# A change to a kernel

A Trainium2 kernel in raw Bass. Each change is traced through the code before it is run; then its result is given, and at the end why.

## The inputs

From the reference program:

~~~python
kernel_name = 'mk_adj_preln_d1_adj_r2_df2ebb'
_drawn_inputs = setup_inputs
def setup_inputs(seed: int=0):
    np.random.seed(seed)
    _w = jnp.asarray
    def _rec_inputs():
        import jax
        import jax.numpy as jnp
        _gk = jax.random.key(seed)
        x = -0.0001538 + 1 * jax.random.normal(jax.random.fold_in(_gk, 1), (32, 256, 384), jnp.float32)
        _a = jax.random.bernoulli(jax.random.fold_in(_gk, 2), 0.0625, (32, 256, 256))
        _a = jnp.logical_or(_a, jnp.eye(256, dtype=bool))
        adj = _a
        return (x, adj)
    x, adj = _rec_inputs()
    def _L0_gnn_setup():
        import jax, jax.numpy as jnp
        import numpy as np
        B, S, H = (4, 1024, 384)
        NUM_HEADS = 6
        HEAD_SIZE = H // NUM_HEADS
        NEG = -9000000000000000.0
        def _heads(x):
            b, s, _ = x.shape
            return x.reshape(b, s, NUM_HEADS, HEAD_SIZE).transpose(0, 2, 1, 3)
        key = jax.random.key(seed)
        ks = jax.random.split(key, 10)
        seq_inputs = jax.random.normal(ks[0], (B, S, H), dtype=jnp.float32)
        gm = jax.random.randint(ks[1], (B, S, S), 0, 2) > 0
        graph_mask = gm | jnp.eye(S, dtype=bool)[None]
        sc = 1.0 / np.sqrt(H)
        Wq = jax.random.normal(ks[2], (H, H), dtype=jnp.float32) * sc
        bq = jnp.zeros((H,), dtype=jnp.float32)
        Wk = jax.random.normal(ks[3], (H, H), dtype=jnp.float32) * sc
        bk = jnp.zeros((H,), dtype=jnp.float32)
        Wv = jax.random.normal(ks[4], (H, H), dtype=jnp.float32) * sc
        bv = jnp.zeros((H,), dtype=jnp.float32)
        Wf = jax.random.normal(ks[5], (H, H), dtype=jnp.float32) * sc
        bf = jnp.zeros((H,), dtype=jnp.float32)
        return {'seq_inputs': seq_inputs, 'Wq': Wq, 'bq': bq, 'Wk': Wk, 'bk': bk, 'Wv': Wv, 'bv': bv, 'Wf': Wf, 'bf': bf, 'graph_mask': graph_mask}
    _L0_gnn_all = _L0_gnn_setup()
    _L0_gnn_in = {k: v for k, v in _L0_gnn_all.items() if k in ('Wq', 'bq', 'Wk', 'bk', 'Wv', 'bv', 'Wf', 'bf')}
    del _L0_gnn_all
    return {'x': x, 'adj': adj, 'L0_gnn_Wq': _L0_gnn_in['Wq'], 'L0_gnn_bq': _L0_gnn_in['bq'], 'L0_gnn_Wk': _L0_gnn_in['Wk'], 'L0_gnn_bk': _L0_gnn_in['bk'], 'L0_gnn_Wv': _L0_gnn_in['Wv'], 'L0_gnn_bv': _L0_gnn_in['bv'], 'L0_gnn_Wf': _L0_gnn_in['Wf'], 'L0_gnn_bf': _L0_gnn_in['bf']}
def setup_inputs(seed=0):
    import zlib
    import numpy as np
    out = dict(_drawn_inputs(seed))
    spreads = {'L0_gnn_bq': (0.0, 0.8),
     'L0_gnn_bk': (0.0, 0.8),
     'L0_gnn_bv': (0.0, 0.1),
     'L0_gnn_bf': (0.0, 0.1)}
    factors = {}
    for name, (base, spread) in spreads.items():
        noise = np.random.default_rng([zlib.crc32(name.encode()), seed]).standard_normal(out[name].shape)
        drawn = base * np.exp(spread * noise) if base else spread * noise
        out[name] = jnp.asarray(drawn.astype(out[name].dtype))
    for name, factor in factors.items():
        out[name] = (out[name] * factor).astype(out[name].dtype)
    return out
~~~

## The kernel

This version passes the check below. Parts that the changes do not touch are left out, as marked.

~~~python
import math
from contextlib import ExitStack
import concourse.bass as bass
from concourse import mybir
F32 = mybir.dt.float32
F16 = mybir.dt.float16
I32 = mybir.dt.int32
# ... lines 8 to 14 stand in the diff
NEG = -9000000000000000.0
H_SCALE = 2.0 ** 10
P_SCALE = 2.0 ** 14
P_RAISE = math.log(P_SCALE)
PE_UNITS = (0, 3)
# ... lines 20 to 27 stand in the diff
    B, S, H = x.shape
    D = H // HEADS
    C = H // P
    QT = S // P
    V1 = D + 1
# ... lines 33 to 35 left out
    assert D * 2 == P and QT == 2 and C == 3 and B % 2 == 0
    ctx = ExitStack()
    with ctx:
        def sb(name, shape, dt):
            return ctx.enter_context(nc.sbuf_tensor(name, shape, dt))
        def bank(name):
            return ctx.enter_context(nc.psum_tensor(name, [P, 512], F32))
        def sem(name):
            return ctx.enter_context(nc.semaphore(name))
        w_raw = sb("w_raw", [P, 4, C, H], F32)
        w_hi = sb("w_hi", [P, 4, C, H], F16)
        w_lo = sb("w_lo", [P, 4, C, H], F16)
        qk_bias = sb("qk_bias", [P, 2, C], F32)
        qk_bias_s = sb("qk_bias_s", [P, 2, C], F32)
        bv_col = sb("bv_col", [P, C], F32)
        bv_wide = sb("bv_wide", [P, C, P], F32)
        bf_row = sb("bf_row", [1, H], F32)
        ones_row = sb("ones_row", [1, P], F32)
        bf_full = sb("bf_full", [P, H], F32)
        zeros = sb("zeros", [P, P], F32)
# ... lines 56 to 68 stand in the diff
        qkv_ratio = sb("qkv_ratio", [P, 3], F32)
        logit_product = sb("logit_product", [P, 2], F32)
        logit_unscale = sb("logit_unscale", [P, 1], F32)
        mask_scale = sb("mask_scale", [P, 1], F32)
        out_unscale = sb("out_unscale", [P, 1], F32)
        x_in = [sb(f"x_in{p}", [P, QT, H], F32) for p in range(RING)]
        adj_in = [sb(f"adj_in{p}", [P, QT, S], adj.dtype) for p in range(2)]
        residual = [sb(f"residual{p}", [P, QT, H], F32) for p in range(RING)]
# ... lines 77 to 82 left out
        normed = sb("normed", [P, QT, H], F32)
# ... lines 84 to 89 left out
        v_lo = [sb(f"v_lo{p}", [P, QT, HEADS, D], F16) for p in range(2)]
# ... lines 91 to 97 left out
        context = [sb(f"context{t}", [P, HEADS, D], F32) for t in range(QT)]
        ct_hi = [sb(f"ct_hi{t}", [P, C, P], F16) for t in range(QT)]
        ct_lo = [sb(f"ct_lo{t}", [P, C, P], F16) for t in range(QT)]
        result = [sb(f"result{t}", [P, H], F32) for t in range(QT)]
        score_bank = [bank("scores0"), bank("scores1")]
        pt_bank = bank("probs_t")
        ctx_bank = bank("ctx")
        ring = [bank(f"ring{n}") for n in range(4)]
        R_HT = ring[0:2]
        R_QK = [ring[0], ring[3], ring[2]]
        R_V = [ring[3], ring[2]]
        R_CT = [ring[1], ring[0]]
        R_OUT = [ring[1], ring[3]]
        ctx_ps = ctx_bank[:, 0:HEADS * V1].rearrange("p (h d) -> p h d", h=HEADS)
        w_in = [sem(f"w_in{n}") for n in range(4)]
        small_in = sem("small_in")
        x_loaded = [sem(f"x_loaded{p}") for p in range(RING)]
        adj_loaded = [sem(f"adj_loaded{p}") for p in range(2)]
        heads_placed = [sem(f"heads_placed{j}") for j in range(C)]
        p_placed = [sem(f"p_placed{u}") for u in range(UNITS)]
        out_stored = [sem(f"out_stored{t}") for t in range(QT)]
        zeros_placed = sem("zeros_placed")
# ... lines 120 to 129 stand in the diff
        bf_ready = sem("bf_ready")
        ones_ready = sem("ones_ready")
        passed = sem("passed")
        moments = sem("moments")
# ... lines 134 to 136 left out
        mask_ready = sem("mask_ready")
# ... lines 138 to 147 left out
        v_lo_ready = sem("v_lo_ready")
# ... lines 149 to 165 left out
        class Batch:
            def __init__(self, i, k):
                self.i, self.k, self.parity, self.slot = i, k, k % 2, k % RING
            def __add__(self, n):
                return Batch(self.i, self.k + n)
            def exists(self):
                return not isinstance(self.i, int) or 0 <= self.k < B
            def index(self):
                return self.i * RING + self.k
            def count(self, per, extra=0):
                assert isinstance(self.i, int) or self.k * per + extra > 0
                return self.i * (RING * per) + (self.k * per + extra)
            def dma_count(self, buffers):
                return self.i * (16 * RING // buffers) + (self.k // buffers + 1) * 16
        def wait(eng, s, value):
            if not isinstance(value, int) or value > 0:
                eng.wait_ge(s, value)
        FIRST_IN_LOOP = 3
        TURNS = (B - 8) // RING
        assert B % RING == 0 and TURNS > 0
# ... lines 186 to 196 stand in the diff
                    cycle(Batch(i, FIRST_IN_LOOP + n))
            for k in range(FIRST_IN_LOOP + RING * TURNS, B + 2):
                cycle(Batch(0, k))
        def nth_dma(u):
# ... lines 201 to 213 left out
        def _(sp):
            def load_x(b):
                sp.dma_start(x_in[b.slot][:], x_v[b.index()]).then_inc(x_loaded[b.slot], 16)
            def load_adj(b):
                sp.dma_start(adj_in[b.parity][:], adj_v[b.index()]).then_inc(adj_loaded[b.parity], 16)
            def store(b, t):
                wait(sp, result_ready, b.count(2, t + 1))
                alone(sp)
                sp.dma_start(out_v[b.index(), t], result[t][:]).then_inc(out_stored[t], 16)
            def place_heads(b, j):
                wait(sp, qk_hi_ready, b.count(C, j + 1))
                wait(sp, qk_lo_ready, b.count(C, j + 1))
                alone(sp)
                for a in range(2):
                    own = slice(D * a, D * a + D)
                    other = slice(D - D * a, 2 * D - D * a)
                    dst, src = heads[b.parity][:, 2 * j + a], split[j]
                    sp.dma_start(dst[own], src[own, 1:4]).then_inc(heads_placed[j], 16)
                    sp.dma_start(dst[other, 0:2], src[own, 0:3:2]).then_inc(heads_placed[j], 16)
            def transpose_probs(b, u):
                if u in PE_UNITS:
                    return
                wait(sp, p_lo_ready, b.count(len(DMA_UNITS), nth_dma(u)))
                alone(sp)
                sp.dma_start_transpose(p_cols[u][:].rearrange("p w a s q -> p (w a s) q"),
# ... lines 239 to 260 stand in the diff
                    place_heads(b, 2)
                if before:
                    transpose_probs(b + -1, 4)
                if (b + -2).exists():
# ... lines 265 to 267 left out
                if here:
                    transpose_probs(b, 0)
                if (b + -2).exists():
                    store(b + -2, 1)
                if here and (b + 4).exists():
                    wait(sp, residual_ready, b.count(2, 2))
                    alone(sp)
                    load_x(b + 4)
                if here:
                    transpose_probs(b, 1)
                if front:
                    place_heads(b + 1, 0)
                if here:
                    transpose_probs(b, 2)
                if front:
                    place_heads(b + 1, 1)
                if (b + 3).exists() and front:
                    wait(sp, mask_ready, (b + 1).count(2, 2))
# ... lines 286 to 290 left out
            for t in range(QT):
                sp.wait_ge(out_stored[t], 16 * (B + 1))
        @block.gpsimd
        def _(pool):
            def normalise(b):
                wait(pool, var_ready, b.count(2, 2))
                pool.tensor_tensor(rstd[:], var_s[:], half[:], ALU.pow).then_inc(rstd_ready, 1)
                pool.wait_ge(rstd_ready, b.count(1, 1))
                wait(pool, ht_ready, b.count(2, 0))
                alone(pool)
                for t in range(QT):
                    pool.tensor_scalar(normed[:, t], x_in[b.slot][:, t], neg_mean[:, t:t + 1],
                                       rstd[:, t:t + 1], ALU.add, ALU.mult).then_inc(norm_ready, 1)
            def make_mask(b):
                wait(pool, adj_loaded[b.parity], b.dma_count(2))
                wait(pool, logits_ready, (b + -1).count(2 * UNITS, 0))
                alone(pool)
                for t in range(QT):
                    pool.tensor_scalar(mask[b.parity][:, t], adj_in[b.parity][:, t], -1.0,
                                       mask_scale[:, 0:1], ALU.add, ALU.mult).then_inc(mask_ready, 1)
            def split_lo(b, j):
                wait(pool, qk_hi_ready, b.count(C, j + 1))
                pool.tensor_tensor(split[j][:, 0:4:3, :], qk32[j][:], split[j][:, 1:3, :],
                                   ALU.subtract).then_inc(qk_lo_ready, 1)
            def add_bias(b):
                wait(pool, x_loaded[b.slot], b.dma_count(RING))
                if (b + -RING).exists():
                    wait(pool, result_ready, (b + -RING).count(2, 2))
                for t in range(QT):
                    pool.tensor_tensor(residual[b.slot][:, t], x_in[b.slot][:, t], bf_full[:],
                                       ALU.add).then_inc(residual_ready, 1)
# ... lines 322 to 327 left out
            pool.memset(ident[:], 0.0).then_inc(pool_const, 1)
            pool.memset(half[:], -0.5).then_inc(pool_const, 1)
            pool.memset(ones_row[:], 1.0).then_inc(pool_const, 1)
            pool.memset(p_raise[:], P_RAISE).then_inc(pool_const, 1)
            pool.wait_ge(pool_const, 4)
# ... lines 333 to 344 stand in the diff
                    normalise(b + 2)
                if here:
                    probs_lo(b, 0)
                if front:
                    make_mask(b + 1)
                if here:
                    probs_lo(b, 1)
                if front:
                    split_lo(b + 1, 0)
                if here:
# ... lines 355 to 364 stand in the diff
                    add_bias(b + 1)
                if here:
                    probs_lo(b, 4)
                if front:
                    split_lo(b + 1, 2)
            cycles(pool, cycle)
        @block.scalar
        def _(act):
            def exps(b, u):
                if u < 3:
                    if (b + -1).exists():
# ... lines 376 to 383 left out
                for a in range(2):
                    act.activation(probs[u % 3][:, a], logits[u % 3][:, a], ACT.Exp,
                                   bias=raised[u % 3][:, a:a + 1], scale=-1.0).then_inc(probs_ready, 1)
            def probs_hi(b, u):
                if u in PE_UNITS:
                    wait(act, pt_ready, b.count(len(PE_UNITS), nth_pe(u)))
                    act.activation(p_cols[u][:, 0].rearrange("p a s q -> p (a s q)"), pt_bank[:],
                                   ACT.Copy).then_inc(pt_hi_ready, 1)
                    return
                wait(act, probs_ready, b.count(2 * UNITS, 2 * u + 2))
                act.activation(p_rows[u][:, 0], probs[u % 3][:], ACT.Copy).then_inc(p_hi_ready, 1)
            def h_hi_part(b):
                for n, (c0, c1, src) in enumerate(((0, 2, R_HT[0]), (2, 3, R_HT[1]))):
                    wait(act, ht_ready, b.count(2, n + 1))
                    act.activation(h_hi[b.parity][:, c0:c1].rearrange("p c s -> p (c s)"),
                                   src[:, 0:(c1 - c0) * S], ACT.Relu).then_inc(h_hi_ready, 1)
            def qk_full(b, j):
                wait(act, qk_ready, b.count(C, j + 1))
                for n in range(2):
                    act.activation(qk32[j][:, n], R_QK[j][:, n * S:(n + 1) * S], ACT.Identity,
                                   bias=qk_bias_s[:, n, j:j + 1], scale=qkv_ratio[:, n:n + 1])\
                       .then_inc(qk32_ready, 1)
            def v_hi_part(b, t):
                wait(act, v_ready, b.count(2, t + 1))
                act.activation(v_hi[b.parity][:, t, :, 0:D], R_V[t][:, 0:H].rearrange("p (h d) -> p h d", d=D),
                               ACT.Copy, scale=qkv_ratio[:, 2:3]).then_inc(v_hi_ready, 1)
            def context_hi(b, t):
                wait(act, ct_ready, b.count(2, t + 1))
                act.activation(ct_hi[t][:].rearrange("p c q -> p (c q)"), R_CT[t][:, 0:H],
                               ACT.Copy).then_inc(ct_hi_ready, 1)
# ... lines 414 to 442 stand in the diff
                    probs_hi(b, 0)
                if front:
                    qk_full(b + 1, 0)
                if here:
# ... lines 447 to 449 left out
                if here:
                    exps(b, 2)
                if front:
                    qk_full(b + 1, 1)
# ... lines 454 to 467 stand in the diff
                    context_hi(b + -1, 1)
                if here:
                    exps(b, 5)
                if front:
                    v_hi_part(b + 1, 0)
            cycles(act, cycle)
        @block.vector
        def _(dve):
            chain = [0]
            def step(*instructions):
                for i in instructions:
                    i.then_inc(dve_chain, 1)
                chain[0] += len(instructions)
                dve.wait_ge(dve_chain, chain[0])
            def mask_and_max(b, u):
                t, j = u // C, u % C
                wait(dve, scores_ready, b.count(UNITS, u + 1))
                if u == 0:
                    wait(dve, mask_ready, b.count(2, 2))
                wait(dve, probs_ready, b.count(2 * UNITS, 2 * u - 4))
                alone(dve)
                for a in range(2):
                    dve.tensor_tensor_reduce(
                        out=logits[u % 3][:, a], in0=score_bank[u % 2][:, a * S:(a + 1) * S],
                        in1=mask[b.parity][:, t], scale=logit_unscale[:, 0:1], scalar=FAR,
                        op0=ALU.add, op1=ALU.min, accum_out=least[u % 3][:, a:a + 1]).then_inc(logits_ready, 1)
# ... lines 494 to 507 left out
            def qk_hi_part(b, j):
                wait(dve, qk32_ready, b.count(2 * C, 2 * j + 2))
                dve.tensor_copy(split[j][:, 1:3], qk32[j][:]).then_inc(qk_hi_ready, 1)
            def v_lo_part(b, t):
                wait(dve, v_hi_ready, b.count(2, t + 1))
                dve.scalar_tensor_tensor(
                    out=v_lo[b.parity][:, t], in0=R_V[t][:, 0:H].rearrange("p (h d) -> p h d", d=D),
                    scalar=qkv_ratio[:, 2:3], in1=v_hi[b.parity][:, t, :, 0:D],
                    op0=ALU.mult, op1=ALU.subtract).then_inc(v_lo_ready, 1)
            def divide(b, t):
                wait(dve, ctx_ready, b.count(UNITS, C * (t + 1)))
                dve.reciprocal(inv_sum[t][:], ctx_ps[:, :, D]).then_inc(inv_ready, 1)
                dve.wait_ge(inv_ready, b.count(2, t + 1))
                dve.tensor_tensor(context[t][:], ctx_ps[:, :, 0:D],
                                  inv_sum[t][:].unsqueeze(2).to_broadcast([P, HEADS, D]),
                                  ALU.mult).then_inc(context_ready, 1)
# ... lines 524 to 528 left out
            def finish(b, t):
# ... lines 530 to 532 left out
                dve.scalar_tensor_tensor(out=result[t][:], in0=R_OUT[t][:, 0:H], scalar=out_unscale[:, 0:1],
                                         in1=residual[b.slot][:, t], op0=ALU.mult,
                                         op1=ALU.add).then_inc(result_ready, 1)
            def layer_stats(b, parts):
                if 0 in parts:
                    wait(dve, x_loaded[b.slot], b.dma_count(RING))
                for t in parts:
                    dve.bn_stats(out=stats[:, t], in_=x_in[b.slot][:, t]).then_inc(moments, 1)
                if 1 not in parts:
                    return
                for t in range(QT):
                    dve.wait_ge(moments, b.count(4, t + 1))
                    alone(dve)
                    dve.bn_aggr(out=mean_var[:, t], in_=stats[:, t]).then_inc(moments, 1)
                dve.wait_ge(moments, b.count(4, 4))
                wait(dve, norm_ready, b.count(2, 0))
                dve.tensor_scalar(var_s[:], mean_var[:, :, 1], EPS, H_SCALE ** -2, ALU.add,
                                  ALU.mult).then_inc(var_ready, 1)
                dve.tensor_scalar(neg_mean[:], mean_var[:, :, 0], -1.0, None,
                                  ALU.mult).then_inc(var_ready, 1)
            def weight_peak(n, out):
# ... lines 554 to 565 stand in the diff
                    out=w_lo[:, n, :, cols], in0=w_raw[:, n, :, cols], scalar=w_scale(n),
                    in1=w_hi[:, n, :, cols], op0=ALU.mult, op1=ALU.subtract).then_inc(w_lo_ready, 1)
# ... lines 568 to 638 stand in the diff
                    qk_hi_part(b + 1, 0)
                if here:
# ... lines 641 to 648 stand in the diff
                    divide(b + -1, 1)
                if front:
# ... lines 651 to 663 stand in the diff
                    layer_stats(b + 3, (1,))
# ... lines 665 to 671 stand in the diff
                    finish(b + -1, 0)
                    context_lo(b + -1, 1)
                if front:
                    v_lo_part(b + 1, 0)
            cycles(dve, cycle)
        @block.tensor
        def _(pe):
            def three(out_ap, a_hi, a_lo, m_hi, m_lo, first, last):
                pe.matmul(out_ap, a_hi, m_hi, start=first, stop=False)
                pe.matmul(out_ap, a_hi, m_lo, start=False, stop=False)
                return pe.matmul(out_ap, a_lo, m_hi, start=False, stop=last)
            def transpose_h(b):
                for t in range(QT):
                    wait(pe, norm_ready, b.count(2, t + 1))
                for n, (c0, c1, dst) in enumerate(((0, 2, R_HT[0]), (2, 3, R_HT[1]))):
                    if (b + -3).exists():
# ... lines 688 to 691 left out
                    for c in range(c0, c1):
                        for t in range(QT):
                            o = (c - c0) * S + t * P
                            mm = pe.transpose(dst[:, o:o + P], normed[:, t, c * P:(c + 1) * P], ident[:])
                    mm.then_inc(ht_ready, 1)
            def project_qk(b, j, parts=(0, 1)):
                if j == 0:
# ... lines 699 to 709 stand in the diff
                                   h_hi[b.parity][:, c], h_lo[b.parity][:, c], c == 0, c == C - 1)
                if 1 in parts:
# ... lines 712 to 718 stand in the diff
                for c in chunks:
                    tok = slice(t * P, (t + 1) * P)
                    mm = three(R_V[t][:, 0:H], h_hi[b.parity][:, c, tok], h_lo[b.parity][:, c, tok],
                               w_hi[:, 2, c], w_lo[:, 2, c], c == 0, c == C - 1)
                if C - 1 in chunks:
                    mm.then_inc(v_ready, 1)
            def scores(b, u):
# ... lines 726 to 729 left out
                for a in range(2):
# ... lines 731 to 734 left out
                    mm = pe.matmul(o, q, h[:, 2], start=False, stop=True)
                mm.then_inc(scores_ready, 1)
            def transpose_probs(b, u):
                wait(pe, pt_lo_ready, b.count(len(PE_UNITS), nth_pe(u) - 1))
                for a in range(2):
                    wait(pe, probs_ready, b.count(2 * UNITS, 2 * u + a + 1))
                    for s in range(QT):
                        o = (a * QT + s) * P
                        mm = pe.transpose(pt_bank[:, o:o + P], probs[u % 3][:, a, s * P:(s + 1) * P], ident[:])
                mm.then_inc(pt_ready, 1)
            def apply_probs(b, u):
# ... lines 746 to 750 left out
                if u == 0:
                    wait(pe, v_lo_ready, b.count(2, 2))
                if j == 0:
                    wait(pe, context_ready, b.count(2, t))
                for a in range(2):
                    h = 2 * j + a
                    for s in range(QT):
# ... lines 758 to 760 left out
                        pe.matmul(ctx_ps[:, h, 0:D], hi, vl, start=False, stop=False)
                        mm = pe.matmul(ctx_ps[:, h], lo, vh, start=False, stop=(s == QT - 1))
                mm.then_inc(ctx_ready, 1)
            def transpose_context(b, t):
                wait(pe, context_ready, b.count(2, t + 1))
                if t == 0 and (b + -1).exists():
                    wait(pe, result_ready, (b + -1).count(2, 1))
                if t == 1 and (b + 2).exists():
                    wait(pe, qk32_ready, (b + 2).count(2 * C, 2))
                for c in range(C):
                    mm = pe.transpose(R_CT[t][:, c * P:(c + 1) * P],
                                      context[t][:, 2 * c:2 * c + 2].rearrange("p h d -> p (h d)"), ident[:])
                mm.then_inc(ct_ready, 1)
            def project_out(b, t):
                wait(pe, ct_lo_ready, b.count(2, t + 1))
                if t == 1 and (b + 2).exists():
                    wait(pe, v_lo_ready, (b + 2).count(2, 1))
                for c in range(C):
                    mm = three(R_OUT[t][:, 0:H], ct_hi[t][:, c], ct_lo[t][:, c],
                               w_hi[:, 3, c], w_lo[:, 3, c], c == 0, c == C - 1)
                mm.then_inc(out_ready, 1)
# ... lines 782 to 789 stand in the diff
            pe.wait_ge(w_in[3], 16)
# ... lines 791 to 799 stand in the diff
                    if u < LAG:
                        if before:
                            apply_probs(b + -1, UNITS - LAG + u)
                    elif here:
                        apply_probs(b, u - LAG)
# ... lines 805 to 812 stand in the diff
                if front:
                    project_qk(b + 1, 0)
                attend(2)
                if before:
# ... lines 817 to 822 stand in the diff
                if b.k == 0:
# ... lines 824 to 830 stand in the diff
                    project_v(b + 1, 0, (0,))
                attend(5)
                if before:
                    transpose_context(b + -1, 1)
                if front:
                    project_v(b + 1, 0, (1, 2))
                    project_v(b + 1, 1)
# ... lines 838 to 856 left out
~~~

## The check

Each version is built for the chip and then run in the instruction-level simulator with its race detector on. The run must end, and the outputs must be finite and agree with the reference within bounds. A version can fail by a data race, a semaphore race, a deadlock, NaN or inf, wrong values, a read of memory that it has not written, or a refusal by the build. The simulator fills memory that was never written with NaN and refuses most reads of bytes that still belong to an earlier tile. The race detector takes semaphore waits and drains, with what follows from them, as order. Queue order serves between TensorE's matmuls and transposes, except in the row-tile case below; on another engine it does not order a compute instruction's write after an earlier compute instruction's read, whatever the distance. It also counts as data races, when nothing orders them, two engines on one PSUM bank and 32-partition quadrant, reads included; two matmuls from different row tiles of one tiling mode into one bank and quadrant; and two Pool instructions in which different Q7 cores both read or both write the same 16 partitions, the cores being counted from each operand's start partition. A wait on an engine's compute instruction covers its earlier compute instructions. Most reads of SBUF or PSUM bytes last written under another tensor's name are refused, padding included.

## Change 1, to the kernel above

~~~diff
--- before.py
+++ after.py
@@ -8,7 +8,6 @@
 ALU = mybir.AluOpType
 ACT = mybir.ActivationFunctionType
 AX_X = mybir.AxisListType.X
-ALL_MAX = bass.bass_isa.ReduceOp.max
 P = 128
 HEADS = 6
 EPS = 1e-5
@@ -20,8 +19,10 @@
 TOP = 2.0 ** 14
 LEAST = 2.0 ** -60
 LEAST_QK = 2.0 ** -10
+W_COL = (0, 1, 4)
 EXPONENT = 0x7F800000
 WARM_UPS = 22
+WARM_UPS_MORE = 14
 FAR = 3.0e38
 RING = 4
 def gnn_attention(nc, x, adj, Wq, bq, Wk, bk, Wv, bv, Wf, bf, out):
@@ -56,13 +57,11 @@
         ident = sb("ident", [P, P], F32)
         half = sb("half", [P, QT], F32)
         p_raise = sb("p_raise", [P, 1], F32)
-        qkv_peak = sb("qkv_peak", [P, 6], F32)
-        qkv_peak_all = sb("qkv_peak_all", [P, 6], F32)
+        peak = sb("peak", [P, 6], F32)
+        peak_all = sb("peak_all", [P, 6], F32)
         qkv_bound = sb("qkv_bound", [P, 6], F32)
         qkv_scale = sb("qkv_scale", [P, 6], F32)
         qkv_unscale = sb("qkv_unscale", [P, 6], F32)
-        f_peak = sb("f_peak", [P, 1], F32)
-        f_peak_all = sb("f_peak_all", [P, 1], F32)
         f_bound = sb("f_bound", [P, 1], F32)
         f_scale = sb("f_scale", [P, 1], F32)
         f_unscale = sb("f_unscale", [P, 1], F32)
@@ -120,10 +119,13 @@
         dve_chain = sem("dve_chain")
         pool_const = sem("pool_const")
         peak_ready = sem("peak_ready")
+        peaks_spread = sem("peaks_spread")
         peaks_joined = sem("peaks_joined")
+        pool_chain = sem("pool_chain")
         scales_ready = sem("scales_ready")
         factors_ready = sem("factors_ready")
         wide_ready = sem("wide_ready")
+        table_loaded = sem("table_loaded")
         w_hi_ready = sem("w_hi_ready")
         w_lo_ready = sem("w_lo_ready")
         bias_ps_ready = sem("bias_ps_ready")
@@ -186,11 +188,11 @@
         def pair(j):
             return slice(j * P, (j + 1) * P)
         def w_scale(n):
-            return f_scale[:, 0:1] if n == 3 else qkv_scale[:, n:n + 1]
+            return f_scale[:, 0:1] if n == 3 else qkv_scale[:, W_COL[n]:W_COL[n] + 1]
         def alone(eng):
             eng.sem_inc(passed, 1)
         def cycles(eng, cycle):
-            for k in range(-1, FIRST_IN_LOOP):
+            for k in range(FIRST_IN_LOOP):
                 cycle(Batch(0, k))
             with eng.Fori(0, TURNS) as i:
                 for n in range(RING):
@@ -239,22 +241,19 @@
                                        p_rows[u][:].rearrange("p w a k -> p (w a k)")).then_inc(p_placed[u], 16)
             def load_w(n, W):
                 sp.dma_start(w_raw[:, n], W.rearrange("(c p) n -> p c n", p=P)).then_inc(w_in[n], 16)
-            def load_column(dst, src):
-                sp.dma_start(dst, src.rearrange("(c p) -> p c", p=P),
-                             allow_slow_non_contiguous=True).then_inc(small_in, 16)
             load_x(Batch(0, 0))
             load_w(0, Wq)
             load_w(1, Wk)
-            load_column(qk_bias[:, 0], bq)
-            load_column(qk_bias[:, 1], bk)
-            load_column(bv_col[:], bv)
-            sp.dma_start(bf_row[:], bf.rearrange("(a n) -> a n", a=1)).then_inc(small_in, 16)
             load_w(2, Wv)
             load_w(3, Wf)
             load_adj(Batch(0, 0))
             for k in range(1, RING):
                 load_x(Batch(0, k))
             load_adj(Batch(0, 1))
+            place_heads(Batch(0, 0), 0)
+            place_heads(Batch(0, 0), 1)
+            sp.wait_ge(mask_ready, 2)
+            load_adj(Batch(0, 2))
             def cycle(b):
                 here, before, front = b.exists(), (b + -1).exists(), (b + 1).exists()
                 if here:
@@ -333,12 +332,36 @@
             pool.affine_select(out=ident[:], in_=ident[:], compare_op=ALU.not_equal, fill=1.0, base=0,
                                pattern=[[-1, P]], channel_multiplier=1).then_inc(pool_const, 1)
             normalise(Batch(0, 0))
-            pool.wait_ge(peak_ready, 6)
-            pool.partition_all_reduce(qkv_peak_all[:], qkv_peak[:], P, ALL_MAX).then_inc(peaks_joined, 1)
-            pool.wait_ge(factors_ready, 2)
+            def chained(count):
+                pool.wait_ge(pool_chain, count)
+            pool.wait_ge(small_in, 64)
+            pool.wait_ge(scales_ready, 1)
+            pool.tensor_tensor(qkv_ratio[:, 0:2], qkv_scale[:, 2:4], qkv_unscale[:, 0:2],
+                               ALU.mult).then_inc(pool_chain, 1)
+            pool.tensor_tensor(logit_product[:, 0:1], qkv_unscale[:, 2:3], qkv_unscale[:, 3:4],
+                               ALU.mult).then_inc(pool_chain, 1)
+            pool.tensor_tensor(logit_product[:, 1:2], qkv_scale[:, 2:3], qkv_scale[:, 3:4],
+                               ALU.mult).then_inc(pool_chain, 1)
+            for n in range(2):
+                pool.tensor_scalar(qk_bias_s[:, n], qk_bias[:, n], qkv_scale[:, 2 + n:3 + n], None,
+                                   ALU.mult).then_inc(factors_ready, 1)
+            chained(3)
+            pool.tensor_scalar(qkv_ratio[:, 0:2], qkv_ratio[:, 0:2], 1.0 / H_SCALE, None,
+                               ALU.mult).then_inc(factors_ready, 1)
+            pool.tensor_scalar(logit_unscale[:], logit_product[:, 0:1], -1.0 / D ** 0.5, None,
+                               ALU.mult).then_inc(factors_ready, 1)
+            pool.tensor_scalar(mask_scale[:], logit_product[:, 1:2], -NEG * D ** 0.5, None,
+                               ALU.mult).then_inc(factors_ready, 1)
+            pool.wait_ge(factors_ready, 5)
+            make_mask(Batch(0, 0))
+            split_lo(Batch(0, 0), 0)
+            normalise(Batch(0, 1))
+            split_lo(Batch(0, 0), 1)
+            split_lo(Batch(0, 0), 2)
+            pool.wait_ge(bf_ready, 1)
+            add_bias(Batch(0, 0))
             def cycle(b):
                 here, before, front = b.exists(), (b + -1).exists(), (b + 1).exists()
-                first = b.k == -1
                 if before:
                     probs_lo(b + -1, 5)
                 if (b + 2).exists():
@@ -355,10 +378,6 @@
                     probs_lo(b, 2)
                 if front:
                     split_lo(b + 1, 1)
-                    if first:
-                        pool.wait_ge(peak_ready, 7)
-                        pool.partition_all_reduce(f_peak_all[:], f_peak[:], P, ALL_MAX).then_inc(peaks_joined, 1)
-                        pool.wait_ge(bf_ready, 1)
                 if here:
                     probs_lo(b, 3)
                 if front:
@@ -414,29 +433,44 @@
             def weights_hi(n, cols=slice(0, H)):
                 act.activation(w_hi[:, n, :, cols], w_raw[:, n, :, cols], ACT.Copy,
                                scale=w_scale(n)).then_inc(w_hi_ready, 1)
+            def load_column(dst, src):
+                act.dma_start(dst, src.rearrange("(c p) -> p c", p=P),
+                              allow_slow_non_contiguous=True).then_inc(small_in, 16)
+            load_column(qk_bias[:, 0], bq)
+            load_column(qk_bias[:, 1], bk)
+            load_column(bv_col[:], bv)
+            act.dma_start(bf_row[:], bf.rearrange("(a n) -> a n", a=1)).then_inc(small_in, 16)
             act.wait_ge(dve_chain, 1)
+            act.wait_ge(pool_const, 5)
+            act.activation(bv_wide[:, 0], zeros[:], ACT.Exp).then_inc(table_loaded, 1)
+            act.wait_ge(table_loaded, 1)
+            h_hi_part(Batch(0, 0))
+            act.wait_ge(scales_ready, 1)
+            for j in range(C):
+                for n in range(2):
+                    weights_hi(n, pair(j))
+            act.wait_ge(factors_ready, 5)
+            qk_full(Batch(0, 0), 0)
             act.wait_ge(small_in, 64)
-            act.wait_ge(pool_const, 5)
             for c in range(C):
                 act.activation(bv_wide[:, c], zeros[:], ACT.Identity,
                                bias=bv_col[:, c:c + 1]).then_inc(wide_ready, 1)
-            h_hi_part(Batch(0, 0))
-            act.wait_ge(scales_ready, 1)
-            for j in range(C):
-                if j == C - 1:
-                    weights_hi(2)
-                for n in range(2):
-                    weights_hi(n, pair(j))
-            act.wait_ge(factors_ready, 2)
+            qk_full(Batch(0, 0), 1)
+            qk_full(Batch(0, 0), 2)
+            act.wait_ge(bias_ps_ready, 1)
+            act.activation(bf_full[:], ctx_bank[:, 0:H], ACT.Copy).then_inc(bf_ready, 1)
+            act.wait_ge(scales_ready, 2)
+            weights_hi(2)
             def cycle(b):
                 here, before, front = b.exists(), (b + -1).exists(), (b + 1).exists()
-                first = b.k == -1
                 if before:
                     probs_hi(b + -1, 5)
-                if front and not first:
+                if front:
                     h_hi_part(b + 1)
                 if here:
                     exps(b, 0)
+                if b.k == 0:
+                    v_hi_part(b, 0)
                 if here:
                     v_hi_part(b, 1)
                     exps(b, 1)
@@ -454,14 +488,14 @@
                 if here:
                     probs_hi(b, 2)
                     exps(b, 3)
-                if b.k == 0:
-                    act.wait_ge(scales_ready, 2)
-                    weights_hi(3)
                 if front:
                     qk_full(b + 1, 2)
                 if here:
                     exps(b, 4)
                     probs_hi(b, 3)
+                if b.k == 0:
+                    act.wait_ge(scales_ready, 3)
+                    weights_hi(3)
                 if here:
                     probs_hi(b, 4)
                 if before:
@@ -554,12 +588,18 @@
                 dve.wait_ge(w_in[n], 16)
                 dve.tensor_reduce(out, w_raw[:, n].rearrange("p c n -> p (c n)"), AX_X, ALU.max,
                                   apply_absolute_value=True).then_inc(peak_ready, 1)
-            def powers(bounds, scales, unscales, nth):
-                step(dve.tensor_scalar(bounds[:].bitcast(I32), bounds[:].bitcast(I32), EXPONENT, None,
+            def powers(cols, bounds, scales, unscales, nth):
+                step(dve.tensor_scalar(bounds[:, cols].bitcast(I32), bounds[:, cols].bitcast(I32), EXPONENT, None,
                                        ALU.bitwise_and))
-                step(dve.tensor_scalar(unscales[:], bounds[:], 1.0 / TOP, None, ALU.mult))
-                dve.reciprocal(scales[:], unscales[:]).then_inc(scales_ready, 1)
+                step(dve.tensor_scalar(unscales[:, cols], bounds[:, cols], 1.0 / TOP, None, ALU.mult))
+                dve.reciprocal(scales[:, cols], unscales[:, cols]).then_inc(scales_ready, 1)
                 dve.wait_ge(scales_ready, nth)
+            def join_peaks(spread, cols, nth):
+                dve.wait_ge(peaks_spread, nth)
+                n = cols.stop - cols.start
+                dve.tensor_reduce(peak_all[:, cols], spread[:, 0:n * P].rearrange("p (n q) -> p n q", n=n), AX_X,
+                                  ALU.max).then_inc(peaks_joined, 1)
+                dve.wait_ge(peaks_joined, nth)
             def weights_lo(n, nth, cols=slice(0, H)):
                 dve.wait_ge(w_hi_ready, nth)
                 dve.scalar_tensor_tensor(
@@ -568,71 +608,64 @@
             for t in range(QT):
                 dve.sem_inc(out_stored[t], 16)
             step(dve.memset(zeros[:], 0.0))
-            dve.memset(qkv_peak[:, 5:6], 0.0).then_inc(peak_ready, 1)
             for p in range(2):
                 dve.memset(v_hi[p][:, :, :, D:V1], 1.0).then_inc(ones_ready, 1)
                 for a in range(2):
                     other = slice(D - D * a, 2 * D - D * a)
                     dve.memset(heads[p][other, a:HEADS:2, 2], 0.0).then_inc(zeros_placed, 1)
             layer_stats(Batch(0, 0), (0, 1))
-            weight_peak(0, qkv_peak[:, 0:1])
-            weight_peak(1, qkv_peak[:, 1:2])
+            weight_peak(0, peak[:, 0:1])
+            weight_peak(1, peak[:, 1:2])
             dve.wait_ge(small_in, 64)
             for n in range(2):
-                dve.tensor_reduce(qkv_peak[:, 3 + n:4 + n], qk_bias[:, n], AX_X, ALU.max,
+                dve.tensor_reduce(peak[:, 2 + n:3 + n], qk_bias[:, n], AX_X, ALU.max,
                                   apply_absolute_value=True).then_inc(peak_ready, 1)
-            weight_peak(2, qkv_peak[:, 2:3])
+            join_peaks(pt_bank, slice(0, 4), 1)
+            step(dve.tensor_scalar(qkv_bound[:, 0:2], peak_all[:, 0:2], LEAST, None, ALU.max),
+                 dve.scalar_tensor_tensor(out=qkv_bound[:, 2:4], in0=peak_all[:, 0:2], scalar=float(H),
+                                          in1=peak_all[:, 2:4], op0=ALU.mult, op1=ALU.add))
+            step(dve.tensor_scalar(qkv_bound[:, 2:4], qkv_bound[:, 2:4], LEAST_QK, None, ALU.max))
+            powers(slice(0, 4), qkv_bound, qkv_scale, qkv_unscale, 1)
             h_lo_part(Batch(0, 0))
-            dve.wait_ge(peaks_joined, 1)
-            step(dve.tensor_scalar(qkv_bound[:, 0:3], qkv_peak_all[:, 0:3], LEAST, None, ALU.max),
-                 dve.scalar_tensor_tensor(out=qkv_bound[:, 3:6], in0=qkv_peak_all[:, 0:3], scalar=float(H),
-                                          in1=qkv_peak_all[:, 3:6], op0=ALU.mult, op1=ALU.add))
-            step(dve.tensor_scalar(qkv_bound[:, 3:5], qkv_bound[:, 3:5], LEAST_QK, None, ALU.max),
-                 dve.tensor_scalar(qkv_bound[:, 5:6], qkv_bound[:, 5:6], LEAST, None, ALU.max))
-            powers(qkv_bound, qkv_scale, qkv_unscale, 1)
-            weights_lo(0, 1, pair(0))
-            weights_lo(1, 2, pair(0))
-            step(dve.scalar_tensor_tensor(out=qkv_ratio[:], in0=qkv_scale[:, 3:6], scalar=1.0 / H_SCALE,
-                                          in1=qkv_unscale[:, 0:3], op0=ALU.mult, op1=ALU.mult),
-                 dve.tensor_tensor(logit_product[:, 0:1], qkv_unscale[:, 3:4], qkv_unscale[:, 4:5], ALU.mult),
-                 dve.tensor_tensor(logit_product[:, 1:2], qkv_scale[:, 3:4], qkv_scale[:, 4:5], ALU.mult),
-                 dve.tensor_scalar(qk_bias_s[:, 0], qk_bias[:, 0], qkv_scale[:, 3:4], None, ALU.mult),
-                 dve.tensor_scalar(qk_bias_s[:, 1], qk_bias[:, 1], qkv_scale[:, 4:5], None, ALU.mult))
-            dve.tensor_scalar(logit_unscale[:], logit_product[:, 0:1], -1.0 / D ** 0.5, None,
-                              ALU.mult).then_inc(factors_ready, 1)
-            dve.tensor_scalar(mask_scale[:], logit_product[:, 1:2], -NEG * D ** 0.5, None,
-                              ALU.mult).then_inc(factors_ready, 1)
-            dve.wait_ge(factors_ready, 2)
+            for j in range(C):
+                for n in range(2):
+                    weights_lo(n, 2 * j + n + 1, pair(j))
+            qk_hi_part(Batch(0, 0), 0)
+            layer_stats(Batch(0, 1), (0, 1))
+            qk_hi_part(Batch(0, 0), 1)
+            weight_peak(2, peak[:, 4:5])
+            qk_hi_part(Batch(0, 0), 2)
+            join_peaks(pt_bank, slice(4, 5), 2)
+            step(dve.tensor_scalar(qkv_bound[:, 4:5], peak_all[:, 4:5], LEAST, None, ALU.max),
+                 dve.tensor_scalar(qkv_bound[:, 5:6], peak_all[:, 4:5], float(H), LEAST, ALU.mult, ALU.max))
+            powers(slice(4, 6), qkv_bound, qkv_scale, qkv_unscale, 2)
+            step(dve.scalar_tensor_tensor(out=qkv_ratio[:, 2:3], in0=qkv_scale[:, 5:6], scalar=1.0 / H_SCALE,
+                                          in1=qkv_unscale[:, 4:5], op0=ALU.mult, op1=ALU.mult))
+            weights_lo(2, 7)
             def scale_output():
-                dve.wait_ge(peaks_joined, 2)
-                step(dve.tensor_scalar(f_bound[:], f_peak_all[:], LEAST, None, ALU.max))
-                powers(f_bound, f_scale, f_unscale, 2)
+                join_peaks(ring[1], slice(5, 6), 3)
+                step(dve.tensor_scalar(f_bound[:], peak_all[:, 5:6], LEAST, None, ALU.max))
+                powers(slice(0, 1), f_bound, f_scale, f_unscale, 3)
                 step(dve.tensor_tensor(out_unscale[:], qkv_unscale[:, 5:6], f_unscale[:], ALU.mult))
             def cycle(b):
                 here, before, front = b.exists(), (b + -1).exists(), (b + 1).exists()
-                first = b.k == -1
                 if here:
                     mask_and_max(b, 0)
                 if before:
                     divide(b + -1, 0)
-                if front and not first:
+                if front:
                     h_lo_part(b + 1)
-                if first:
-                    weights_lo(0, 3, pair(1))
-                    weights_lo(1, 4, pair(1))
-                    weights_lo(2, 5)
                 if here:
                     mask_and_max(b, 1)
+                if b.k == 0:
+                    v_lo_part(b, 0)
+                if here:
                     v_lo_part(b, 1)
                 if (b + -2).exists():
                     finish(b + -2, 1)
-                if first:
-                    weights_lo(0, 6, pair(2))
-                    weights_lo(1, 7, pair(2))
-                    dve.wait_ge(bias_ps_ready, 1)
-                    dve.tensor_copy(bf_full[:], ctx_bank[:, 0:H]).then_inc(bf_ready, 1)
                 if b.k == 0:
-                    scale_output()
+                    weight_peak(3, peak[:, 5:6])
+                    layer_stats(b + 2, (0, 1))
                 if here:
                     mask_and_max(b, 2)
                 if front:
@@ -641,8 +674,6 @@
                     probs_lo(b, 0)
                 if before:
                     context_lo(b + -1, 0)
-                if first:
-                    layer_stats(b + 2, (0, 1))
                 if here:
                     mask_and_max(b, 3)
                 if before:
@@ -651,13 +682,10 @@
                     qk_hi_part(b + 1, 1)
                 if (b + 3).exists():
                     layer_stats(b + 3, (0,))
-                if first:
-                    weight_peak(3, f_peak[:])
+                if b.k == 0:
+                    scale_output()
                 if here:
                     mask_and_max(b, 4)
-                if b.k == 0:
-                    weights_lo(3, 8, pair(0))
-                    weights_lo(3, 8, pair(1))
                 if front:
                     qk_hi_part(b + 1, 2)
                 if (b + 3).exists():
@@ -665,7 +693,7 @@
                 if here:
                     mask_and_max(b, 5)
                 if b.k == 0:
-                    weights_lo(3, 8, pair(2))
+                    weights_lo(3, 8)
                 if here:
                     probs_lo(b, 3)
                 if before:
@@ -699,11 +727,13 @@
                     wait(pe, h_lo_ready, b.count(2, 2))
                 if j == 1 and (b + -3).exists():
                     wait(pe, result_ready, (b + -3).count(2, 2))
+                elif j == 1 and (b + -1).exists():
+                    wait(pe, v_lo_ready, (b + -1).count(2, 1))
                 if j == 2 and (b + -1).exists():
                     wait(pe, v_lo_ready, (b + -1).count(2, 2))
                 for n in parts:
                     if not (b + -1).exists():
-                        pe.wait_ge(w_lo_ready, 2 * j + n + (2 if j == C - 1 else 1))
+                        pe.wait_ge(w_lo_ready, 2 * j + n + 1)
                     for c in range(C):
                         col = pair(j)
                         mm = three(R_QK[j][:, n * S:(n + 1) * S], w_hi[:, n, c, col], w_lo[:, n, c, col],
@@ -712,7 +742,7 @@
                     mm.then_inc(qk_ready, 1)
             def project_v(b, t, chunks=range(C)):
                 if not (b + -1).exists():
-                    pe.wait_ge(w_lo_ready, 5)
+                    pe.wait_ge(w_lo_ready, 7)
                     pe.wait_ge(ones_ready, 2)
                 if 0 in chunks:
                     wait(pe, qk32_ready, b.count(2 * C, 4 + 2 * t))
@@ -782,8 +812,19 @@
             pe.wait_ge(dve_chain, 1)
             for _ in range(WARM_UPS):
                 pe.matmul(ring[2][:, 0:P], zeros[:], zeros[:], start=True, stop=True)
+            def spread_peaks(bank, cols):
+                for n in range(cols.start, cols.stop):
+                    o = (n - cols.start) * P
+                    mm = pe.transpose(bank[:, o:o + P], peak[:, n:n + 1].to_broadcast([P, P]), ident[:])
+                mm.then_inc(peaks_spread, 1)
             pe.wait_ge(pool_const, 5)
             transpose_h(Batch(0, 0))
+            pe.wait_ge(peak_ready, 4)
+            spread_peaks(pt_bank, slice(0, 4))
+            for _ in range(WARM_UPS_MORE):
+                pe.matmul(ring[2][:, 0:P], zeros[:], zeros[:], start=True, stop=True)
+            for j in range(C):
+                project_qk(Batch(0, 0), j)
             pe.wait_ge(small_in, 64)
             pe.matmul(ctx_bank[:, 0:H], ones_row[:], bf_row[:], start=True, stop=False)
             pe.wait_ge(wide_ready, C)
@@ -791,9 +832,11 @@
             for c in range(C):
                 mm = pe.matmul(ctx_bank[:, 0:H], bv_wide[:, c], w_raw[:, 3, c], start=False, stop=(c == C - 1))
             mm.then_inc(bias_ps_ready, 1)
+            pe.wait_ge(peak_ready, 5)
+            pe.wait_ge(peaks_joined, 1)
+            spread_peaks(pt_bank, slice(4, 5))
             def cycle(b):
                 here, before, front = b.exists(), (b + -1).exists(), (b + 1).exists()
-                first = b.k == -1
                 def attend(u):
                     if here:
                         scores(b, u)
@@ -805,8 +848,11 @@
                     if here and u - 1 in PE_UNITS:
                         transpose_probs(b, u - 1)
                 attend(0)
-                if front and not first:
+                if front:
                     transpose_h(b + 1)
+                if b.k == 0:
+                    project_v(b, 0)
+                    project_v(b, 1)
                 if (b + -2).exists():
                     project_out(b + -2, 1)
                 attend(1)
@@ -817,6 +863,9 @@
                     transpose_context(b + -1, 0)
                 if front:
                     project_qk(b + 1, 1)
+                if b.k == 0:
+                    pe.wait_ge(peak_ready, 6)
+                    spread_peaks(ring[1], slice(5, 6))
                 attend(3)
                 if front:
                     project_qk(b + 1, 2)
@@ -824,7 +873,7 @@
                     pe.wait_ge(bf_ready, 1)
                 attend(4)
                 if b.k == 1:
-                    pe.wait_ge(w_lo_ready, 10)
+                    pe.wait_ge(w_lo_ready, 8)
                 if before:
                     project_out(b + -1, 0)
                 if front:
~~~

### Trace

1. The diff in order:
- Header: `ALL_MAX` goes; `W_COL` and `WARM_UPS_MORE` arrive.
- Buffers: `peak` and `peak_all` [P,6] replace four tiles.
- Semaphores: `peaks_spread`, `pool_chain`, `table_loaded`.
- `cycles` starts at k=0, not -1.
- SP: the four small loads leave; `place_heads(0,0..1)` and `load_adj(2)` are hoisted.
- Pool: the all-reduces go; factors, mask 0, split_lo, normalise 1 and add_bias 0 come before the cycles.
- ACT: small loads, an Exp into `bv_wide[:,0]`, weights, `qk_full(0,*)`, the `bf_full` copy; v_hi(0,0) and weights_hi(3) move.
- DVE: peak joins, scale columns, layer_stats and v_lo moved.
- PE: `spread_peaks` into `pt_bank` and `ring[1]`, `project_qk(0,*)` hoisted, `project_v(0,*)` in cycle 0, a new `elif` wait, w_lo thresholds 7 and 8.

2. Is the cross-partition maximum right? `pe.transpose(..., peak[:, n:n+1].to_broadcast([P, P]), ident[:])` has in[p,q]=peak[p], so out[q,p]=peak[p]. Each partition gets all 128 peaks. The reduce over X of [P,n,P] gives [P,n]. Four columns fill 512 fp32, one bank. The input is SBUF with a free step of 0, the output PSUM. fp32 passes. The operand is legal by the printed rules.

3. Column renumbering. Bounds 0,1 are Wq,Wk; 2,3 are H*peak+bias; 4 is Wv; 5 is H*peak of v, floored by `LEAST`. `W_COL` maps to 0,1,4. `qkv_ratio[:,0:2]` = scale 2:4 × unscale 0:2, then /H_SCALE; column 2 is scale 5 × unscale 4. `out_unscale` keeps column 5, and `logit_product` uses 2 and 3. All agree with the old 3:6 against 0:3 arithmetic. The factors are powers of two, so the split product is exact.

4. `peak_ready` now counts 2 weights + 2 biases = 4, then Wv = 5, Wf = 6. PE waits 4, 5, 6. The old memset of column 5 is gone; no spread reads column 5 before `weight_peak(3)`.

5. Pool factors. `chained(3)` orders the three products before the in-place scale. `factors_ready` gets 2+1+1+1 = 5, as the waits ask. ACT waits 5 before `qk_full`. DVE reads `logit_unscale` after `mask_ready`, which Pool raises after its own wait for 5. Column 2 of `qkv_ratio` is a DVE `step`; ACT reads it after `v_ready`, which follows `w_lo_ready` 7, a later DVE instruction. All Pool operands start at partition 0, so each Q7 core keeps its own 16 partitions.

6. Does the preamble deadlock? PE transposes h, waits for peak 4, spreads. DVE joins, raises `scales_ready` 1, then does h_lo(0). ACT's h_hi(0) precedes its scales wait. ACT converts weights (w_hi 1..6), DVE makes w_lo 1..6, and PE waits 2j+n+1 = 1..6. `qk_full(0,0)` feeds qk_hi, then Pool split_lo. DVE `layer_stats(1)` gives `var_ready` 4 and needs `norm_ready` 2, already there; Pool `normalise(1)` follows. `qk_full(0,2)` is ahead of ACT's `bias_ps_ready` wait, so DVE reaches join 2. PE reaches spread 2 after bias and peak 5, which follows qk_hi(0,1). `scales_ready` 2 releases weights_hi(2), w_hi 7, w_lo 7. No cycle of waits.

7. Banks in the preamble. The second `pt_bank` spread waits for `peaks_joined` 1. Its next writer, `transpose_probs(0,0)`, waits for `probs_ready`, which follows mask_and_max(0,0), after join 2. The additional warm-ups write `ring[2]` before `project_qk(0,2)`; both are TensorE, and the Trainium skill states that matmuls complete in program order. `ring[0]` is rewritten after `h_lo_ready` 2.

8. ctx_bank: ACT now reads it for `bf_full`. PE's first context write comes after project_v(0), which needs w_lo 7, hence ACT's weights_hi(2), issued after the copy. This closes even before `pe.wait_ge(bf_ready, 1)`.

9. `bv_wide[:,0]` is written twice by ACT. The second write follows `act.wait_ge(table_loaded, 1)`. The bias input has `small_in` 64. All four DMAs are counted before anyone passes, so no partial total is used.

10. Cycle 0, ring[3]. project_v(0,0) writes it after qk32 ≥ 4; t=1 writes ring[2] after 6. Then project_qk(1,1) rewrites ring[3]. The old wait, result_ready of b-3, does not exist for b=1 or 2. The new `elif` waits `v_lo_ready` 1 and 3, the last readers of R_V[0]. project_qk(1,2) waits 2.

11. Cycle 0, ring[1]. transpose_h(1) fills it; project_qk(1,0) waits `h_lo_ready` 4 before the peak spread. The h_lo body, including its wait on h_hi, is left out. DVE joins after mask_and_max(0,3). Can transpose_h(2) overwrite before the join? `norm_ready` 6 does not prove it, since layer_stats(2) precedes the join. However, scores(1,0) comes first and reuses score_bank[0], last read by mask_and_max(0,4), which DVE issues after the join wait. The wait in scores is left out (lines 726 to 729), but that bank needs it in any version.

12. Cycle 0 progress. PE: scores 0, transpose_h(1), project_v, scores 1. DVE: mask 0, h_lo(1), mask 1, v_lo(0,0), v_lo(0,1), weight_peak(3), layer_stats(2). ACT: h_hi(1), exps 0, v_hi both, exps 1. Pool waits in normalise(2) for `var_ready` 6 and `ht_ready` 4; neither depends on Pool's later work. PE's peak 6 precedes mask 2 on DVE. `scales_ready` 3 precedes mask 4, and ACT's wait for it is after exps 4. weights_lo(3,8) needs w_hi 7+1 = 8; project_out waits w_lo 6+1+1 = 8.

13. Same-engine reuse. bn_aggr(1) rewrites `mean_var`, read by DVE's var ops of batch 0. DVE has waited `peaks_spread` 1, after transpose_h(0), after norm, after `var_ready` 2. For batch 2, the h_hi(1) chain serves by way of `var_ready` 4. For batch 3, the `step` waits in `scale_output` cover earlier DVE work. Pool's `rstd` rewrite follows `var_ready` 4, which follows DVE's wait for `norm_ready` 2.

14. Removed k=-1 work. make_mask(0), split_lo(0,*), qk_hi(0,*), add_bias(0), heads 0 and 1, and load_adj(2) behind `mask_ready` 2 all reappear. heads 2 stays in SP's cycle 0. layer_stats(1) and (2) each occur once; cycle 0 then does batch 3. The loop runs k=3..6, where no `b.k == 0` branch fires.

15. No fault follows. The riskiest new access is the DVE read of ring[1] against transpose_h(2), closed through scores(1,0)'s bank reuse; next is ring[3], closed by `wait(pe, v_lo_ready, (b + -1).count(2, 1))`. The remaining doubt is in left-out lines and in the broadcast transpose operand. The forecast is a pass.

Verdict before the run: it passes the check (chance of passing: 85 in 100).

### Result

The version passed the check.

## Why change 1 passed

A near version deadlocked:

~~~text
DeadlockException: Deadlock detected!
simulate(): machine quiescent with 8 timeline(s) still parked — deadlock:
  The program has branches, so an instruction said to be still to come may never run.
  Core 0: PE is stuck at I-4098 (EventSemaphore, just before kernel.py:708): w_lo_ready (Sem134) is 8 and must be >= 10. Everything found on this core that adds to it has run; DVE I-2547 (TensorScalarPtr, kernel.py:605) is the last in program order.
  Core 0: ACT is stuck at I-1417 (Activation, kernel.py:431): ct_ready (Sem167) is 1 and must be >= 2. PE I-4134 (Matmult, kernel.py:801) would add 1, but comes 32 instructions after I-4098, where PE is stuck; 22 more instructions would add to it.
[cut]
~~~

From that version to this one:

~~~diff
--- before.py
+++ after.py
@@ -874,5 +874,5 @@
                 attend(4)
                 if b.k == 1:
-                    pe.wait_ge(w_lo_ready, 10)
+                    pe.wait_ge(w_lo_ready, 8)
                 if before:
                     project_out(b + -1, 0)
~~~

The place that could most easily break is the count on `w_lo_ready`. Each `weights_lo` call adds one.

The old code made ten calls: six for the Wq and Wk column pairs, one for Wv and three for Wf. This version makes six in the `for j in range(C)` loop, one in `weights_lo(2, 7)` and one in `weights_lo(3, 8)`, so eight in all. `pe.wait_ge(w_lo_ready, 8)` before the first `project_out` therefore asks for exactly the last increment, the one that covers all of Wf.

The near version differs only in keeping 10 there. Its message says that `w_lo_ready` "is 8 and must be >= 10" and that everything found that adds to it has run. PE stops there, so `transpose_context` for t=1 never raises `ct_ready` to 2, and ACT is stuck on that.

The rule comes from the code and the message: a wait must not exceed the sum of the increments that can run. In the kernel before the change the tenth increment existed, so 10 was right.

The other changed thresholds agree as well: `2 * j + n + 1` takes 1 to 6 in the order in which DVE issues the pairs, and `project_v` waits for 7, raised from 5 because `weights_lo(2, 7)` is now the seventh call.

The trace in hindsight. The forecast was right. Step 12 decided it: "project_out waits w_lo 6+1+1 = 8" is the exact count that the near version misses, and step 6 has 1 to 6 and 7 right. Step 11 named the left-out wait in `scores` and rested the ring[1] reuse on it. It also left the body of h_lo unseen. The pass settles, for the simulator only, the doubt over the broadcast transpose operand and the ring[1] reuse. The chip is not run.

To carry over. When a change merges or splits the calls that increment a semaphore, recount all increments in issue order and compare every wait on that semaphore, including waits in a branch that runs for one batch only.
